# A change to a kernel

A Trainium2 kernel in raw Bass for eight cores. Each change is traced through the code before it is run; then its result is given, and at the end why.

## The inputs

From the reference program:

~~~python
kernel_name = 'mk_seq_postln_d1_jaxref_1024_42eae8'
~~~

The reference program's inputs, by name, type and shape, before any split over the cores:

~~~text
L0_attn_x: float32 [4, 4096, 1024]
L0_attn_W1_q: float32 [2048, 64]
L0_attn_W2_q: float32 [2048, 64]
L0_attn_W1_k: float32 [1024, 64]
L0_attn_W2_k: float32 [1024, 64]
L0_attn_W_v: float32 [1024, 1024]
L0_attn_b_v: float32 [1024]
L0_attn_W_o: float32 [1024, 1024]
L0_attn_b_o: float32 [1024]
L0_ffn_w_router: float32 [1024, 8]
L0_ffn_w_gate: float32 [8, 1024, 1408]
L0_ffn_w_up: float32 [8, 1024, 1408]
L0_ffn_w_down: float32 [8, 1408, 1024]
~~~

## The kernel

This version passes the check below. Parts that the changes do not touch are left out, as marked.

~~~python
from contextlib import ExitStack
import numpy as np
import ml_dtypes
import concourse.bass as bass
import concourse.mybir as mybir
from concourse.bass_utils import run_bass_kernel_spmd
F32 = mybir.dt.float32
I32 = mybir.dt.int32
U16 = mybir.dt.uint16
U32 = mybir.dt.uint32
BF16 = mybir.dt.bfloat16
AF = mybir.ActivationFunctionType
ALU = mybir.AluOpType
AX = mybir.AxisListType
B, T, D, H, DH, C6 = 4, 4096, 1024, 16, 64, 6
NKT = 32
NSLOT = 16
NG = 4
HFF = 1408
NE = 8
NHC = 11
CAP = 576
HALF = CAP // 2
SLOT_TILES = [(0, 128), (128, 128), (256, 128), (384, 128), (512, 64)]
SLOT_ROWS = NE * CAP
GU = NHC * 2 * 8 * 128
WD = NHC * D
BIG = GU + WD + 8 * NSLOT * 128
ROW = D + 8
NOWHERE = 8192.0
SCALE = float(6.0 ** -0.5)
JSIGN = [1.0, -1.0, 1.0, 1.0, -1.0, 1.0]
TILES_A = [0, 3, 4, 7, 8, 11, 12, 15, 16, 19, 20, 23, 24, 27, 28, 31]
TILES_B = [1, 2, 5, 6, 9, 10, 13, 14, 17, 18, 21, 22, 25, 26, 29, 30]
def parts(g, s):
    if s < 8 * g + 2:
        return [(s, 0, 0)]
    if s < 8 * g + 4:
        return [(s, 128, 128), (s + 4, 384, 0)]
    return [(s, 256, 0), (s + 1, 256, 256)]
def nsteps(g):
    return 8 * g + 5
def build_program():
    nc = bass.Bass("TRN2", target_bir_lowering=False)
    xt_h = nc.dram_tensor("x_t", [128, NSLOT, 8, 257], F32, kind="ExternalInput").ap()
    xq_h = nc.dram_tensor("xq", [NSLOT * 128, D], F32, kind="ExternalInput").ap()
    masks_h = nc.dram_tensor("masks", [128, NG, 8, 128], BF16, kind="ExternalInput").ap()
    ident_h = nc.dram_tensor("ident_hbm", [128, 128], F32, kind="ExternalInput").ap()
    wkq_h = nc.dram_tensor("w_kq", [128, 8, 384], F32, kind="ExternalInput").ap()
    wv_h = nc.dram_tensor("W_v", [128, 8, D], F32, kind="ExternalInput").ap()
    bvt_h = nc.dram_tensor("b_v_t", [128, 8, 128], F32, kind="ExternalInput").ap()
    signs_h = nc.dram_tensor("signs", [128, H // 2], F32, kind="ExternalInput").ap()
    wo_h = nc.dram_tensor("W_o", [D, D], F32, kind="ExternalInput").ap()
    bob_h = nc.dram_tensor("b_o_b", [128, D], F32, kind="ExternalInput").ap()
    wr_h = nc.dram_tensor("w_router", [D, NE], F32, kind="ExternalInput").ap()
    wgu_h = nc.dram_tensor("w_gate_up", [NE, 128, NHC, 2, 8, 128], F32, kind="ExternalInput").ap()
    wd_h = nc.dram_tensor("w_down", [NE, 128, NHC, D], F32, kind="ExternalInput").ap()
    tri_h = nc.dram_tensor("tri", [128, 256], BF16, kind="ExternalInput").ap()
    slot0_h = nc.dram_tensor("slot0", [128, NE], F32, kind="ExternalInput").ap()
    xs_h = nc.dram_tensor("x_slots", [SLOT_ROWS, ROW], U16, kind="Internal").ap()
    xr_h = nc.dram_tensor("x_rows", [NSLOT * 128, D], BF16, kind="Internal").ap()
    own_h = nc.dram_tensor("own_slot", [128, 5 * NE], F32, kind="ExternalInput").ap()
    tok_h = nc.dram_tensor("own_token", [128, NSLOT], F32, kind="ExternalInput").ap()
    out_h = nc.dram_tensor("out_q", [NSLOT * 128, D], F32, kind="ExternalOutput").ap()
    with ExitStack() as st0:
        sb = lambda *a: st0.enter_context(nc.sbuf_tensor(*a))
        sem = lambda n: st0.enter_context(nc.semaphore(n))
# ... lines 68 to 85 left out
        with ExitStack() as st1:
            sb1 = lambda *a: st1.enter_context(nc.sbuf_tensor(*a))
            Vb = big[:, 0:NKT * H // 2 * 3 * DH].rearrange("p (k h n) -> p k h n", k=NKT, h=H // 2)
            masks = sb1("masks_sb", [128, NG, 8, 128], BF16)
            wo_sb = sb1("wo_sb", [128, 8, D], BF16)
# ... lines 91 to 93 left out
            JLKT = sb1("JLKT", [128, NKT * 128], BF16)
            LQT = sb1("LQT", [128, NSLOT * 128], BF16)
            with ExitStack() as stA:
                phase_a(nc, stA, sem, xt_h, ident_h, wkq_h, wv_h, wr_h, tri_h, slot0_h, own_h, tok_h, signs_h, masks_h, wo_h, bob_h, bvt_h,
                        xs_h, ident, rtr_f, rtr, epsb, tri, slot0, own_slot, tok, signs, masks, wo_sb, bob, bvt, Vb, JLKT, LQT)
            with ExitStack() as stB:
                phase_b(nc, stB, sem, xq_h, masks, wo_sb, bob, bvt, attnT, signs, ident, xr_h, comb_t,
                        rtr, epsb, tri, slot0, tok, slots, most, xs_h, Vb, JLKT, LQT, moved, wgu_h, wd_h, big, wgu, wd0, gu_in, wd_in)
        fullest = nc.values_load(most[0:1, 0:1])
        with nc.If(fullest <= CAP):
            with ExitStack() as stS:
                routed_experts(nc, stS, sem, wgu_h, wd_h, out_h, xs_h, xr_h, ident, own_slot, epsb, moved, big, wgu, wd0, gu_in, wd_in)
        with nc.Else():
            with ExitStack() as stD:
                dense_experts(nc, stD, sem, wgu_h, wd_h, out_h, xr_h, ident, comb_t, epsb, moved, big, wgu, wd0, gu_in, wd_in)
    return nc
def phase_a(nc, st, sem, xt_h, ident_h, wkq_h, wv_h, wr_h, tri_h, slot0_h, own_h, tok_h, signs_h, masks_h, wo_h, bob_h, bvt_h,
            xs_h, ident, rtr_f, rtr, epsb, tri, slot0, own_slot, tok, signs, masks, wo_sb, bob, bvt, Vb, JLKT, LQT):
    sb = lambda *a: st.enter_context(nc.sbuf_tensor(*a))
    ps = lambda *a: st.enter_context(nc.psum_tensor(*a))
# ... lines 114 to 145 left out
    def v_room(kt):
        return Vb[:, kt].rearrange("p q (i d) -> p q i d", i=3)[:, :, 0:3:2, :]
    with nc.Block() as blk:
        @blk.gpsimd
        def _(g):
            def load_x(j):
                if j >= 3:
                    g.wait_ge(other, j - 2)
                g.dma_start(out=xt[j % 3][:], in_=xt_h[:, j]).then_inc(x_in[j % 3], 16)
            load_x(0)
            for c in range(4):
                part = slice(2 * c, 2 * c + 2)
                g.dma_start(out=wv[:, part, :], in_=wv_h[:, part, :]).then_inc(weights[c], 16)
                g.dma_start(out=wkq[:, part, :], in_=wkq_h[:, part, :]).then_inc(weights[c], 16)
            load_x(1)
            load_x(2)
            g.dma_start(out=ident[:], in_=ident_h).then_inc(ready, 16)
            g.dma_start(out=rtr_f[:], in_=wr_h.rearrange("(dc p) n -> p dc n", p=128)).then_inc(ready, 16)
            g.dma_start(out=tri[:], in_=tri_h).then_inc(ready, 16)
            g.dma_start(out=slot0[:], in_=slot0_h).then_inc(ready, 16)
            g.dma_start(out=signs[:], in_=signs_h).then_inc(ready, 16)
            g.dma_start(out=own_slot[:], in_=own_h).then_inc(ready, 16)
            g.dma_start(out=tok[:], in_=tok_h).then_inc(ready, 16)
            for j in range(3, NSLOT):
                load_x(j)
                if j == 4:
                    g.dma_start(out=masks[:], in_=masks_h).then_inc(late, 16)
                if 5 <= j < 9:
                    part = slice(2 * (j - 5), 2 * (j - 4))
                    g.dma_start(out=wo_sb[:, part, :],
                                in_=wo_h.rearrange("(dc p) n -> p dc n", p=128)[:, part, :]).then_inc(late, 16)
                if j == 9:
                    g.dma_start(out=bob[:], in_=bob_h).then_inc(late, 16)
                if j == 10:
                    g.dma_start(out=bvt, in_=bvt_h).then_inc(late, 16)
            g.wait_ge(ready, 16 * 7)
            g.wait_ge(late, 16 * 7)
        @blk.sync
        def _(sy):
            sy.wait_ge(zeros, 1)
            for n in range(SLOT_ROWS // 128):
                if n % 4 == 0:
                    sy.wait_ge(other, 5 + n // 4)
                sy.dma_start(out=xs_h[n * 128:(n + 1) * 128, :], in_=zrow[:].bitcast(U16)).then_inc(cleared, 16)
            sy.wait_ge(cleared, 16 * (SLOT_ROWS // 128))
        @blk.tensor
        def _(te):
            def project(j):
                x = xt[j % 3]
                k = pKQ[j % 2]
                te.wait_ge(x_in[j % 3], 16 * (j // 3 + 1))
                if j >= 1:
                    te.wait_ge(v_own, j)
                if j >= 2:
                    te.wait_ge(kq_out, j - 1)
                for dc in range(8):
                    if j == 0 and dc % 2 == 0:
                        te.wait_ge(weights[dc // 2], 32)
                    for nb in range(2):
                        te.matmul(pV[0][:, nb * 512:(nb + 1) * 512], x[:, dc, 1:129], wv[:, dc, nb * 512:(nb + 1) * 512],
                                  start=(dc == 0), stop=(dc == 7))
                    te.matmul(k[:, 0:256], x[:, dc, 1:129], wkq[:, dc, 0:256], start=(dc == 0), stop=False)
                for dc in range(8):
                    ins = te.matmul(k[:, 128:256], x[:, dc, 0:128], wkq[:, dc, 256:384], start=False, stop=(dc == 7))
                ins.then_inc(own, 1)
                if j >= 1:
                    te.wait_ge(v_other, j)
                for dc in range(8):
                    te.matmul(k[:, 256:384], x[:, dc, 129:257], wkq[:, dc, 0:128], start=(dc == 0), stop=(dc == 7))
                    for nb in range(2):
                        ins = te.matmul(pV[1][:, nb * 512:(nb + 1) * 512], x[:, dc, 129:257], wv[:, dc, nb * 512:(nb + 1) * 512],
                                        start=(dc == 0), stop=(dc == 7))
                ins.then_inc(other, 1)
            def turn(j):
                te.wait_ge(scaled, j + 1)
                if j:
                    te.wait_ge(heads_done, j)
                for t in range(3):
                    ins = te.transpose(pL[:, t, :], lsc[j % 2][:, 2 * t:2 * t + 2, :].rearrange("p a b -> p (a b)"), ident[:])
                ins.then_inc(turned, 1)
            for j in range(NSLOT):
                project(j)
                if j == 2:
                    te.wait_ge(ready, 16 * 7)
                if j >= 2:
                    turn(j - 2)
            turn(NSLOT - 2)
            turn(NSLOT - 1)
        @blk.vector
        def _(v):
# ... lines 236 to 276 left out
            v.memset(lsc[1][:], 0.0)
            v.memset(Vb[:, :, :, DH:2 * DH], 1.0)
            v.drain()
            for j in range(NSLOT):
# ... lines 281 to 291 left out
        def _(s):
            def take_kq(j):
                s.wait_ge(other, j + 1)
                if j:
                    s.wait_ge(outered, j)
                s.copy(kq[:], pKQ[j % 2][:].rearrange("p (n w i) -> p n w i", w=2, i=4))
                s.drain().then_inc(kq_out, 1)
            def take_own(j):
                s.wait_ge(own, j + 1)
                s.copy(v_room(2 * j), pV[0][:].rearrange("p (q i d) -> p q i d", i=2, d=DH))
                s.drain().then_inc(v_own, 1)
            def norm(j):
                s.wait_ge(squared, j + 1)
                if j >= 2:
                    s.wait_ge(scaled, j - 1)
                s.activation(rln[:], ssq[j % 2][:], AF.Ln)
                s.drain()
                s.activation(rnrm[j % 2][:], rln[:], AF.Exp, bias=0.0, scale=-0.5)
                s.drain().then_inc(normed, 1)
            def take_heads(j):
                s.wait_ge(turned, j + 1)
                s.copy(JLKT[:, 2 * j * 128:(2 * j + 1) * 128], pL[:, 0, :])
                s.copy(JLKT[:, (2 * j + 1) * 128:(2 * j + 2) * 128], pL[:, 2, :])
                s.copy(LQT[:, j * 128:(j + 1) * 128], pL[:, 1, :])
                s.drain().then_inc(heads_done, 1)
            for j in range(NSLOT):
                take_own(j)
                take_kq(j)
                norm(j)
                if j >= 2:
                    take_heads(j - 2)
            take_heads(NSLOT - 2)
            take_heads(NSLOT - 1)
RING = 6
RES = 3
def phase_b(nc, st, sem, xq_h, masks, wo_sb, bob, bvt, attnT, signs, ident, xr_h, comb_t,
            rtr, epsb, tri, slot0, tok, slots, most, xs_h, Vb, JLKT, LQT, moved, wgu_h, wd_h, big, wgu, wd0, gu_in, wd_in):
    sb = lambda *a: st.enter_context(nc.sbuf_tensor(*a))
    ps = lambda *a: st.enter_context(nc.psum_tensor(*a))
    LQZ = sb("LQZ", [128, 2, 512], BF16)
    PT = [sb("PT%d" % i, [128, 2, 512], BF16) for i in range(RING)]
# ... lines 333 to 361 left out
    pS = [ps("pS%d" % i, [128, 2, 512], F32) for i in range(2)]
    pAV = ps("pAV", [128, 2, 512], F32)
    pX = ps("pX", [128, D], F32)
    q_spread = sem("qs")
    score = sem("sc")
    expd = sem("exp")
    masked = sem("msk")
    av = sem("av")
    av_out = sem("avo")
    sums = sem("sms")
    inverted = sem("inv")
# ... lines 373 to 384 left out
    route = sem("rt")
    logits = sem("lgt")
    soft_in = sem("sfi")
    soft = sem("sft")
# ... lines 389 to 391 left out
    kept = sem("kpt")
    def step(g, p, s):
        return sum(8 * nsteps(i) for i in range(g)) + p * nsteps(g) + s
    def place_of(n):
        for g in range(NG):
            if n < step(g + 1, 0, 0):
                r = n - step(g, 0, 0)
                return g, r // nsteps(g), r % nsteps(g)
    def after(P):
        return step(P // 8, P % 8, nsteps(P // 8))
    def behind(n, d):
        for P in range(8 * NG):
            if n == after(P) + d:
                return P
    def diag(g, p, s):
        return 40 * g + 5 * p + s - 8 * g
    def rooms(g):
        if g < NG - 1:
            return [pX[:]] * 4
        return [pX[:]] + [b[:].rearrange("p a b -> p (a b)") for b in (pS[0], pS[1], pAV)]
    def turned(room, half):
        return room[:, half * 512:half * 512 + 512].bitcast(BF16).rearrange("p (a b) -> p a b", a=8)
    STEPS = step(NG, 0, 0)
    LAST = 8 * NG - 1
    def by_scalar(P):
        return P < 16 or P % 8 == 7
    def inversions(P):
        return sum(1 for i in range(P + 1) if by_scalar(i))
    def rest(qt):
        return res_last if qt == NSLOT - 1 else res[qt % RES][:]
    EVERY = [0, 22, 36, 50]
    SOON = dict(add=8, moments=9, deviation=10, subtract=11, split=12, turn_hi=15, turn_lo=16, take_hi=17, take_lo=18,
                router=20, logits=21)
    LATER = dict(add=8, moments=9, deviation=12, subtract=13, split=14, turn_hi=18, turn_lo=19, take_hi=20, take_lo=21,
                 router=23, logits=24)
    WORK = [None, SOON, LATER, LATER]
    def worked(n, name):
        g = place_of(n)[0]
        for qq in range(4):
            if g and n == step(g, 0, 0) + 7 + qq * EVERY[g] + WORK[g][name]:
                return qq
    def routing(n, d):
        g = place_of(n)[0]
        return g and n == step(g, 0, 0) + 7 + 3 * EVERY[g] + WORK[g]["logits"] + d
    with nc.Block() as blk:
        @blk.gpsimd
        def _(gq):
            gq.wait_ge(bias_set, 1)
            for g in range(NG):
                for qt in range(4 * g, 4 * g + 4):
                    if qt < NSLOT - 1:
                        gq.wait_ge(xq_in[qt % RES], 16 * (qt // RES + 1))
                    else:
                        gq.wait_ge(xq_last, 16)
                    gq.tensor_tensor(rest(qt), rest(qt), bob[:], ALU.add)
                    gq.drain().then_inc(resid, 1)
                if g == NG - 1:
                    gq.wait_ge(av_out, 16 * NG)
                    for hc in range(NHC):
                        gq.dma_start(out=wgu[:, hc], in_=wgu_h[0, :, hc]).then_inc(gu_in[hc], 16)
                gq.wait_ge(placed, g + 1)
                for qt in range(4 * g, 4 * g + 4):
                    for j in range(2):
                        gq.indirect_dma_start(
                            out=xs_h, out_offset=bass.IndirectOffsetOnAxis(ap=slots[:, qt, j:j + 1], axis=0),
                            in_=acc_t[:, qt % 4, :].bitcast(U16), in_offset=None,
                            bounds_check=SLOT_ROWS - 1, oob_is_err=False).then_inc(moved, 16)
        @blk.sync
        def _(sy):
            def keep(qt):
                sy.wait_ge(xf, qt + 1)
                sy.dma_start(out=xr_h[qt * 128:(qt + 1) * 128, :], in_=acc_t[:, qt % 4, 0:D]).then_inc(kept, 16)
            for qt in range(NSLOT - 1):
                if qt >= RES:
                    sy.wait_ge(xf, qt - RES + 1)
                sy.dma_start(out=rest(qt), in_=xq_h[qt * 128:(qt + 1) * 128, :]).then_inc(xq_in[qt % RES], 16)
                if qt >= RES:
                    keep(qt - RES)
            sy.wait_ge(av_out, 16 * NG)
            sy.dma_start(out=rest(NSLOT - 1), in_=xq_h[(NSLOT - 1) * 128:NSLOT * 128, :]).then_inc(xq_last, 16)
            for qt in range(NSLOT - 1 - RES, NSLOT):
                keep(qt)
            sy.wait_ge(kept, 16 * NSLOT)
        @blk.tensor
        def _(te):
            def scores(g, p, s):
                n = step(g, p, s)
                if s == 0:
                    te.wait_ge(q_spread, 8 * g + p + 1)
                if n >= 2:
                    te.wait_ge(expd, n - 1)
                for kc, off, at in parts(g, s):
                    for i in range(2):
                        half = slice(64 * i, 64 * i + 64)
                        ins = te.matmul(pS[n % 2][:, i, at:at + 512 - off], JLKT[half, kc * 128:(kc + 1) * 128],
                                        LQZ[half, p % 2, off:512], start=True, stop=True,
                                        tile_position=(64 * i, 0))
                ins.then_inc(score, 1)
            def attend(g, p, s):
                n = step(g, p, s)
                if s >= 8 * g:
                    te.wait_ge(masked, diag(g, p, s) + 1)
                else:
                    te.wait_ge(expd, n + 1)
                for i in range(2):
                    if s == 0 and n:
                        te.wait_ge(av_out, 2 * (8 * g + p) - 1 + i)
                    for kc, off, at in parts(g, s):
                        ins = te.matmul(pAV[:, i, off:512], Vb[:, kc, p, 64 * i:64 * i + 128],
                                        PT[n % RING][:, i, at:at + 512 - off],
                                        start=(kc == 0), stop=(kc == 8 * g + 5))
                ins.then_inc(av, 1)
            def due(n):
                return [m for m in (n - 4, n - 3) if m >= 0 and (place_of(m)[2] == 0) == (m == n - 4)]
            def project(g, qq, c0, c1):
                room = rooms(g)[qq]
                if c0 == 0:
                    te.wait_ge(attn_done, 8 * (g + 1))
                    if g == NG - 1:
                        te.wait_ge(av_out, 16 * NG)
                    if g < NG - 1 and qq == 0 and g:
                        te.wait_ge(placed, g)
                    if g == NG - 1 and qq == 0:
                        te.wait_ge(placed, g)
                    if g < NG - 1 and qq:
                        te.wait_ge(logits, 4 * g + qq)
                for cp in range(c0, c1):
                    for nb in range(2):
                        ins = te.matmul(room[:, nb * 512:(nb + 1) * 512], attnT[g % 2][:, cp, qq * 128:(qq + 1) * 128],
                                        wo_sb[:, cp, nb * 512:(nb + 1) * 512], start=(cp == 0), stop=(cp == 7))
                if c1 == 8:
                    ins.then_inc(wo, 1)
# ... lines 524 to 528 left out
            def turn_lo(g, qq):
                for dc in range(8):
                    ins = te.transpose(turned(rooms(g)[qq], 1)[:, dc, :], xlo_t[:, dc * 128:(dc + 1) * 128], ident[:])
                ins.then_inc(xf_t, 1)
            def router(g, qq):
                te.wait_ge(xf_td, 2 * (4 * g + qq + 1))
                room = rooms(g)[qq]
                for dc in range(8):
                    te.matmul(room[:, 0:16], xfT_t[:, dc, :], rtr[:, dc, :], start=(dc == 0), stop=False)
                for dc in range(8):
                    ins = te.matmul(room[:, 0:8], xfTlo_t[:, dc, :], rtr[:, dc, 0:8], start=False, stop=(dc == 7))
                ins.then_inc(route, 1)
            def count(g):
                te.wait_ge(picked, g + 1)
                for t in range(4):
                    te.matmul(pX[:, 8 * t:8 * t + 8], tri[:, 0:128], chosen[:, t, :], start=True, stop=False)
                    for u in range(t):
                        te.matmul(pX[:, 8 * t:8 * t + 8], tri[:, 128:256], chosen[:, u, :], start=False, stop=False)
                    ins = te.matmul(pX[:, 8 * t:8 * t + 8], tri[:, 128:256], chosen_sum[:], start=False, stop=True)
                ins.then_inc(counted, 1)
            for g in range(NG):
                for p in range(8):
                    for s in range(nsteps(g)):
                        n = step(g, p, s)
                        scores(g, p, s)
                        for m in due(n):
                            attend(*place_of(m))
                        if 3 <= n < 11:
                            dc = n - 3
                            for nb in range(2):
                                ins = te.matmul(pX[:, nb * 512:(nb + 1) * 512], bvt[:, dc, :],
                                                wo_sb[:, dc, nb * 512:(nb + 1) * 512], start=(dc == 0), stop=(dc == 7))
                            if dc == 7:
                                ins.then_inc(bias_in, 1)
                        if g:
                            o = (n - step(g, 0, 0) - 7) % EVERY[g]
                            qq = (n - step(g, 0, 0) - 7) // EVERY[g]
                            if 0 <= qq < 4 and o < 8:
                                if g == 1 and qq == 0 and o == 0:
                                    te.wait_ge(bias_set, 1)
                                project(g - 1, qq, o, o + 1)
                            if worked(n, "turn_hi") is not None:
                                turn_hi(g - 1, worked(n, "turn_hi"))
                            if worked(n, "turn_lo") is not None:
                                turn_lo(g - 1, worked(n, "turn_lo"))
                            if worked(n, "router") is not None:
                                router(g - 1, worked(n, "router"))
                            if routing(n, 5):
                                count(g - 1)
            for m in range(STEPS - 3, STEPS):
                attend(*place_of(m))
            for qq in range(3):
                project(NG - 1, qq, 0, 8)
            for qq in range(4):
                turn_hi(NG - 1, qq)
                turn_lo(NG - 1, qq)
                if qq == 0:
                    project(NG - 1, 3, 0, 8)
                router(NG - 1, qq)
            count(NG - 1)
            te.wait_ge(placed, NG)
            te.matmul(pX[:, 32:40], tri[:, 128:256], chosen_sum[:], start=True, stop=True).then_inc(counted, 1)
        @blk.scalar
        def _(s):
            def exps(n):
                s.wait_ge(score, n + 1)
                if n >= RING:
                    s.wait_ge(av, n - RING + 1)
                s.activation(PT[n % RING][:], pS[n % 2][:], AF.Exp, bias=0.0, scale=SCALE).then_inc(expd, 1)
            def invert(P):
                s.wait_ge(sums, P + 1)
                s.activation(inv[:], inv[:], AF.Ln)
                s.drain()
                s.activation(inv[:], inv[:], AF.Exp, bias=0.0, scale=-1.0)
                s.drain().then_inc(inverted, 1)
            def deviation(qt):
                s.wait_ge(var, qt + 1)
                s.activation(rln1[:], mv[:, 1:2], AF.Ln, bias=epsb[:, 0:1], scale=1.0)
                s.drain()
                s.activation(rstd1[:], rln1[:], AF.Exp, bias=0.0, scale=-0.5)
                s.drain().then_inc(rstd, 1)
            def softmax(g):
                s.wait_ge(soft_in, g + 1)
                s.activation(e8[:], l8[:], AF.Exp)
                s.drain().then_inc(soft, 1)
            for n in range(STEPS):
                g = place_of(n)[0]
                exps(n)
                P = behind(n, 4)
                if P is not None and by_scalar(P):
                    invert(P)
                if worked(n, "deviation") is not None:
                    deviation(4 * (g - 1) + worked(n, "deviation"))
                if routing(n, 2):
                    softmax(g - 1)
            def take_hi(qt):
                s.wait_ge(xf_t, 2 * qt + 1)
                s.wait_ge(route, qt)
                s.copy(xfT_t[:], turned(rooms(NG - 1)[qt % 4], 0))
                s.drain().then_inc(xf_td, 1)
            def take_lo(qt):
                s.wait_ge(xf_t, 2 * qt + 2)
                s.copy(xfTlo_t[:], turned(rooms(NG - 1)[qt % 4], 1))
                s.drain().then_inc(xf_td, 1)
            invert(LAST)
            deviation(NSLOT - 4)
            for qt in range(NSLOT - 4, NSLOT):
                if qt + 1 < NSLOT:
                    deviation(qt + 1)
                take_hi(qt)
                take_lo(qt)
            softmax(NG - 1)
        @blk.vector
        def _(v):
            def mask(g, p, s):
                n = step(g, p, s)
                d = s - 8 * g
                both = PT[n % RING]
                v.wait_ge(expd, n + 1)
                if d < 2:
                    v.tensor_mul(both[:, :, 0:128], both[:, :, 0:128],
                                 masks[:, g, d, :].unsqueeze(1).broadcast_to([128, 2, 128]))
                elif d < 4:
                    v.tensor_mul(both[:, :, 0:256], both[:, :, 0:256],
                                 masks[:, g, 2 * d - 2:2 * d, :].rearrange("p a b -> p (a b)").unsqueeze(1).broadcast_to([128, 2, 256]))
                else:
                    for i in range(2):
                        quarters = both[:, i, :].rearrange("p (k b) -> p k b", k=4)[:, 0:4:2, :]
                        v.tensor_mul(quarters, quarters, masks[:, g, 6:8, :])
                v.drain().then_inc(masked, 1)
            def spread_q(P):
                g, p = P // 8, P % 8
                if P >= 2:
                    q = P - 2
                    v.wait_ge(score, after(q))
                v.tensor_scalar(LQZ[:, p % 2, :], LQT[:, g * 512:(g + 1) * 512], signs[:, p:p + 1], None, ALU.mult)
                v.drain().then_inc(q_spread, 1)
            def take_av(P):
                v.wait_ge(av, after(P))
                for i in range(2):
                    v.tensor_copy(avs[:, i, :], pAV[:, i, :])
                    v.drain().then_inc(av_out, 1)
            def gather_sums(P):
                v.tensor_copy(inv[0:64, :], avs[64:128, 0, :])
                v.tensor_copy(inv[64:128, :], avs[0:64, 1, :])
                v.drain().then_inc(sums, 1)
            def scale_heads(P):
                g, p = P // 8, P % 8
                if by_scalar(P):
                    v.wait_ge(inverted, inversions(P))
                else:
                    v.reciprocal(inv[:], inv[:])
                    v.drain()
                if g >= 2 and p == 0:
                    v.wait_ge(wo, 4 * (g - 1))
                v.tensor_tensor(attnT[g % 2][0:64, p, :], avs[0:64, 0, :], inv[0:64, :], ALU.mult)
                v.tensor_tensor(attnT[g % 2][64:128, p, :], avs[64:128, 1, :], inv[64:128, :], ALU.mult)
                v.drain().then_inc(attn_done, 1)
# ... lines 687 to 699 left out
            def normalize(g, qq):
                subtract(g, qq)
                split(g, qq)
            def subtract(g, qq):
# ... lines 704 to 706 left out
                if qt:
                    v.wait_ge(xf_t, 2 * qt)
                if g and qq == 0:
                    v.wait_ge(moved, 16 * 8 * g)
                    v.wait_ge(kept, 16 * 4 * g)
# ... lines 712 to 731 left out
            def take_logits(g, qq):
                v.wait_ge(route, 4 * g + qq + 1)
                v.tensor_copy(lg[:, qq, :], rooms(g)[qq][:, 0:16])
                v.drain().then_inc(logits, 1)
            def each(ap):
                return ap.unsqueeze(2).broadcast_to([128, 4, NE])
            def softmax_in(g):
                v.tensor_tensor(l8[:], lg[:, :, 0:8], lg[:, :, 8:16], ALU.add)
                v.drain()
                v.reduce_max(one4[:], l8[:], axis=AX.X)
                v.drain()
                v.tensor_tensor(l8[:], l8[:], each(one4[:]), ALU.subtract)
                v.drain().then_inc(soft_in, 1)
            def choose(g):
                v.wait_ge(soft, g + 1)
                v.reduce_sum(one4[:], e8[:], axis=AX.X)
                v.drain()
                v.reciprocal(two4[:], one4[:])
                v.drain()
                v.tensor_tensor(scr[:], e8[:], each(two4[:]), ALU.mult)
                v.drain()
                for t in range(4):
                    v.max(top[:, t, :], scr[:, t, :])
                v.drain()
                v.tensor_tensor(one4[:], top[:, :, 0], top[:, :, 1], ALU.add)
                v.memset(top[:, :, 2:8], -1.0e30)
                v.drain()
                for t in range(4):
                    v.match_replace(swept[:, t, :], top[:, t, :], scr[:, t, :], -2.0e30)
                v.tensor_scalar(one4[:], one4[:], 1.0, 1e-20, ALU.mult, ALU.add)
                v.drain()
                v.tensor_single_scalar(mask8[:], swept[:], -1.0e29, ALU.is_lt)
                v.reciprocal(two4[:], one4[:])
                v.drain()
                v.tensor_copy(chosen[:], mask8[:])
                v.drain().then_inc(picked, 1)
                v.tensor_mul(pick[:], mask8[:], scr[:])
                v.drain()
                v.tensor_tensor(comb_t[:, 4 * g:4 * g + 4, :], pick[:], each(two4[:]), ALU.mult)
                v.drain()
            def place(g):
                cg = comb_t[:, 4 * g:4 * g + 4, :]
                pos = pX[:, 0:32].rearrange("p (t e) -> p t e", t=4)
                v.wait_ge(counted, g + 1)
                v.tensor_tensor(sl[:], pos, slot0[:].unsqueeze(1).broadcast_to([128, 4, NE]), ALU.add)
                v.tensor_scalar(slm[:], pos, float(CAP), 65536.0, ALU.is_ge, ALU.mult)
                v.reduce_sum(group_sum[:], chosen[:].rearrange("p t e -> p e t"), axis=AX.X)
                v.drain()
                v.tensor_add(chosen_sum[:], chosen_sum[:], group_sum[:])
                v.tensor_add(sl[:], sl[:], slm[:])
                v.drain()
                v.tensor_mul(slm[:], sl[:], mask8[:])
                v.scalar_tensor_tensor(sln[:], sl[:], -8192.0, mask8[:], ALU.add, ALU.mult)
                v.drain()
                v.tensor_reduce(one4[:], sln[:], axis=AX.X, op=ALU.min)
                v.reduce_max(two4[:], slm[:], axis=AX.X)
                v.drain()
                v.tensor_scalar(slots[:, 4 * g:4 * g + 4, 0], one4[:], 8192.0, None, ALU.add)
                v.tensor_copy(slots[:, 4 * g:4 * g + 4, 1], two4[:])
                v.tensor_tensor(sln[:], sln[:], each(one4[:]), ALU.is_equal)
                v.tensor_tensor(slm[:], slm[:], each(two4[:]), ALU.is_equal)
                v.tensor_scalar(tags[:, :, 1], one4[:], 8192.0, None, ALU.add)
                v.tensor_copy(tags[:, :, 0], tok[:, 4 * g:4 * g + 4])
                v.drain()
                v.tensor_mul(sln[:], sln[:], cg)
                v.tensor_mul(slm[:], slm[:], cg)
                v.drain()
                v.reduce_sum(tags[:, :, 2], sln[:], axis=AX.X)
                v.reduce_sum(tags[:, :, 3], slm[:], axis=AX.X)
                v.drain().then_inc(placed, 1)
            v.memset(chosen_sum[:], 0.0)
            v.drain()
            spread_q(0)
            for n in range(STEPS):
                g, p, s = place_of(n)
                if behind(n, 6) is not None:
                    scale_heads(behind(n, 6))
                if behind(n, 2) is not None:
                    take_av(behind(n, 2))
                if s >= 8 * g:
                    mask(g, p, s)
                if behind(n, 3) is not None:
                    gather_sums(behind(n, 3))
                if s == 1 and 8 * g + p < LAST:
                    spread_q(8 * g + p + 1)
                if n == 14:
                    v.wait_ge(bias_in, 1)
                    v.tensor_tensor(bob[:], pX[:], bob[:], ALU.add)
                    v.drain().then_inc(bias_set, 1)
                if worked(n, "add") is not None:
                    add_rest(g - 1, worked(n, "add"))
                if worked(n, "moments") is not None:
                    moments(g - 1, worked(n, "moments"))
                if worked(n, "subtract") is not None:
                    subtract(g - 1, worked(n, "subtract"))
                if worked(n, "split") is not None:
                    split(g - 1, worked(n, "split"))
                if worked(n, "take_hi") is not None:
                    take_hi(g - 1, worked(n, "take_hi"))
                if worked(n, "take_lo") is not None:
                    take_lo(g - 1, worked(n, "take_lo"))
                if worked(n, "logits") is not None:
                    take_logits(g - 1, worked(n, "logits"))
                if routing(n, 1):
                    softmax_in(g - 1)
                if routing(n, 3):
                    choose(g - 1)
                if routing(n, 6):
                    place(g - 1)
            take_av(LAST)
            gather_sums(LAST)
            scale_heads(LAST)
            add_rest(NG - 1, 0)
            moments(NG - 1, 0)
            for qq in range(4):
                if qq < 3:
                    add_rest(NG - 1, qq + 1)
# ... lines 849 to 862 left out
def dense_experts(nc, st, sem, wgu_h, wd_h, out_h, xr_h, ident, comb_t, epsb, moved, big, wgu, wd_sb, gu_in, wd0_in):
    sb = lambda *a: st.enter_context(nc.sbuf_tensor(*a))
    ps = lambda *a: st.enter_context(nc.psum_tensor(*a))
# ... lines 866 to 895 left out
    PER = 4 * NHC
    with nc.Block() as blk:
        @blk.gpsimd
        def _(g):
            g.wait_ge(moved, 16 * 2 * NSLOT)
            g.dma_start(out=wd_sb, in_=wd_h[0]).then_inc(wd0_in[0], 16)
            for e in range(1, NE):
                for hc in range(NHC):
                    g.wait_ge(gate, PER * (e - 1) + 4 * (hc + 1))
                    g.dma_start(out=wgu[:, hc, 0],
                                in_=wgu_h[e, :, hc, 0]).then_inc(wg_in, 16)
                    g.wait_ge(up, PER * (e - 1) + 4 * (hc + 1))
                    g.dma_start(out=wgu[:, hc, 1],
                                in_=wgu_h[e, :, hc, 1]).then_inc(wu_in, 16)
                g.wait_ge(down, NSLOT * e)
                g.dma_start(out=wd_sb, in_=wd_h[e]).then_inc(wd_in, 16)
        @blk.tensor
        def _(te):
# ... lines 914 to 921 left out
            for e in range(NE):
                if e:
                    te.wait_ge(wg_in, 16 * NHC * e)
                else:
                    for hc in range(NHC):
                        te.wait_ge(gu_in[hc], 16)
# ... lines 928 to 944 left out
                if e:
                    te.wait_ge(wd_in, 16 * e)
                else:
                    te.wait_ge(wd0_in[0], 16)
                te.wait_ge(hidden, PER * (e + 1))
# ... lines 950 to 958 left out
        def _(s):
            for e in range(NE):
                for i in range(PER):
                    n = PER * e + i
                    s.wait_ge(gate, n + 1)
                    if n >= 2:
                        s.wait_ge(hidden, n - 1)
                    s.activation(sG[n % 2][:], pG[n % 2][:], AF.Silu)
                    s.drain().then_inc(silu, 1)
            for t in range(NSLOT):
                s.wait_ge(var, t + 1)
                s.activation(rln2[:], st2[:, 1:2], AF.Ln, bias=epsb[:, 0:1], scale=1.0 / D)
                s.drain()
                s.activation(rstd2[:], rln2[:], AF.Exp, bias=0.0, scale=-0.5)
                s.drain().then_inc(rstd, 1)
        @blk.vector
        def _(v):
            for t in range(NSLOT):
                v.wait_ge(xf_t, t + 1)
                v.tensor_copy(xfT[:, :, t * 128:(t + 1) * 128], pT3[:])
                v.drain().then_inc(xfT_done, 1)
            for e in range(NE):
                for i in range(PER):
                    n = PER * e + i
                    hc, tc = i // 4, i % 4
                    v.wait_ge(silu, n + 1)
                    v.wait_ge(up, n + 1)
                    v.tensor_tensor(ht_sb[:, hc, tc * 512:(tc + 1) * 512], sG[n % 2][:], pU[n % 2][:], ALU.mult)
                    v.drain().then_inc(hidden, 1)
                for t in range(NSLOT):
                    v.wait_ge(down, NSLOT * e + t + 1)
                    if e < NE - 1:
                        v.scalar_tensor_tensor(acc_t[:, t, :], pD[:], comb_t[:, t, e:e + 1], acc_t[:, t, :],
                                               ALU.mult, ALU.add)
                        v.drain().then_inc(added, 1)
                        continue
                    v.scalar_tensor_tensor(acc_t[:, t, :], pD[:], comb_t[:, t, e:e + 1], acc_t[:, t, :],
                                           ALU.mult, ALU.add, accum_out=st2[:, 0:1])
                    v.drain().then_inc(added, 1)
                    v.tensor_scalar(st2[:, 0:1], st2[:, 0:1], 1.0 / D, None, ALU.mult)
                    v.drain()
                    v.tensor_scalar(xc2, acc_t[:, t, :], st2[:, 0:1], None, ALU.subtract)
                    v.drain()
                    v.scalar_tensor_tensor(sq2, xc2, 1.0, xc2, ALU.mult, ALU.mult, accum_out=st2[:, 1:2])
                    v.drain().then_inc(var, 1)
                    v.wait_ge(rstd, t + 1)
                    if t:
                        v.wait_ge(out_st, 16 * t)
                    v.tensor_scalar(outst[t % 2], xc2, rstd2[:, 0:1], None, ALU.mult)
                    v.drain().then_inc(out_set, 1)
        @blk.sync
        def _(sy):
            sy.wait_ge(moved, 16 * 2 * NSLOT)
            sy.dma_start(out=acc_t[:], in_=xr_h.rearrange("(t p) d -> p t d", p=128)).then_inc(acc_in, 16)
            for t in range(NSLOT):
                sy.wait_ge(out_set, t + 1)
                sy.dma_start(out=out_h[t * 128:(t + 1) * 128, :], in_=outst[t % 2]).then_inc(out_st, 16)
            sy.wait_ge(out_st, 16 * NSLOT)
ZB = 5
def routed_experts(nc, st, sem, wgu_h, wd_h, out_h, xs_h, xr_h, ident, own_slot, epsb, moved, big, wgu, wd0, gu_in, wd_in):
    sb = lambda *a: st.enter_context(nc.sbuf_tensor(*a))
    ps = lambda *a: st.enter_context(nc.psum_tensor(*a))
# ... lines 1021 to 1062 left out
    PER = 2 * NHC
    def room(e, t):
        return (10 * e + 10 + t if e < NE - 1 else 10 * e + 5 + t) % 2
    def loads(e):
        return e // 3 + (e % 3 > 0)
    def rows_stores(i, n):
        return (n - i + ZB - 1) // ZB
    def out_stores(i, n):
        return (n - i + 1) // 2 - (5 - i + 1) // 2
    with nc.Block() as blk:
        @blk.gpsimd
        def _(g):
            def load_gate_up(e, hc):
                g.dma_start(out=wgu[:, hc], in_=wgu_h[e, :, hc]).then_inc(gu_in[hc], 16)
            def load_down(e):
                g.dma_start(out=wd[e % 2], in_=wd_h[e]).then_inc(wd_in[e % 2], 16)
            def fetch_sums(e):
                g.wait_ge(indexed, e + 1)
                g.wait_ge(turned, 5 * (e + 1))
                for i in range(ZB):
                    g.wait_ge(rows_st[i], 16 * rows_stores(i, 5 * e))
                for t, (r0, nr) in enumerate(SLOT_TILES):
                    g.indirect_dma_start(
                        out=xs[e % 3][0:nr, t, 0:D], out_offset=None, in_=xr_h,
# ... lines 1087 to 1106 left out
            for e in range(NE):
                for hc in range(NHC):
                    if e + 1 < NE:
                        g.wait_ge(up, PER * e + 2 * (hc + 1))
                        load_gate_up(e + 1, hc)
                    if e and hc == 1:
                        fetch_sums(e)
                for t in range(5):
# ... lines 1115 to 1124 left out
        def _(sy):
            def load_slots(e):
                if e >= 3:
                    sy.wait_ge(summed, 5 * (e - 2))
                    sy.wait_ge(indexed, e - 2)
                sy.dma_start(out=xs[e % 3][:, 0:4, :].bitcast(U16),
                             in_=xs_h[e * CAP:e * CAP + 512, :].rearrange("(t p) d -> p t d", p=128)).then_inc(xs_in[e % 3], 16)
                sy.dma_start(out=xs[e % 3][0:64, 4, :].bitcast(U16), in_=xs_h[e * CAP + 512:(e + 1) * CAP, :]).then_inc(xs_in[e % 3], 16)
            sy.wait_ge(moved, 16 * 2 * NSLOT)
            for t, (r0, nr) in enumerate(SLOT_TILES):
                sy.dma_start(out=xs[0][0:nr, t, :].bitcast(U16), in_=xs_h[r0:r0 + nr, :]).then_inc(xs_first[t], 16)
            for t in range(5):
                sy.wait_ge(xs_first[t], 16)
            for e in range(1, NE):
                load_slots(e)
            for e in range(NE - 3, NE):
                sy.wait_ge(xs_in[e % 3], 32 * loads(e))
        @blk.tensor
        def _(te):
            def turn(e, t):
                r0, nr = SLOT_TILES[t]
                u = t if e == 0 else 10 * e - 5 + t
                if e:
                    te.wait_ge(xs_in[e % 3], 32 * loads(e))
                else:
                    te.wait_ge(xs_first[t], 16)
                if t >= 2:
# ... lines 1152 to 1161 left out
            for e in range(NE):
                te.wait_ge(xsT_done, 5 * (e + 1) if e else 3)
                for hc in range(NHC):
                    te.wait_ge(gu_in[hc], 16 * (e + 1))
                    for hf in range(2):
                        if e == 0 and hc == 0 and hf == 1:
                            te.wait_ge(xsT_done, 5)
                        n = PER * e + 2 * hc + hf
# ... lines 1170 to 1181 left out
                        ins.then_inc(up, 1)
                    if hc >= 2 and hc % 2 == 0 and e + 1 < NE:
                        turn(e + 1, hc // 2 - 1)
                te.wait_ge(wd_in[e % 2], 16 * (e // 2 + 1))
                te.wait_ge(hidden, PER * (e + 1))
                for t, (r0, nr) in enumerate(SLOT_TILES):
                    k = 5 * e + t
                    if t >= 2:
                        te.wait_ge(summed, k - 1)
                    elif e < NE - 1:
                        te.wait_ge(xsT_done, 5 * (e + 2))
                    else:
                        te.wait_ge(summed, 5 * e)
                    for hc in range(NHC):
                        for nb in range(2):
                            if t < 4:
                                ins = te.matmul(pD[room(e, t)][:, nb * 512:(nb + 1) * 512], ht[:, hc, r0:r0 + nr],
                                                wd[e % 2][:, hc, nb * 512:(nb + 1) * 512], start=(hc == 0), stop=(hc == NHC - 1))
                            else:
                                ins = te.matmul(pD[room(e, t)][64 * nb:64 * nb + 64, nb * 512:(nb + 1) * 512], ht[:, hc, r0:r0 + nr],
                                                wd[e % 2][:, hc, nb * 512:(nb + 1) * 512], start=(hc == 0), stop=(hc == NHC - 1),
# ... lines 1203 to 1205 left out
        def _(s):
            def take_turned(e, t):
                r0, nr = SLOT_TILES[t]
                u = t if e == 0 else 10 * e - 5 + t
                s.wait_ge(turned, 5 * e + t + 1)
                s.copy(xsT[e % 2][:, :, r0:r0 + nr], pDT[u % 2][:, :, 0:nr])
                s.drain().then_inc(xsT_done, 1)
            def finish(e, t):
                k, nr = 5 * e + t, SLOT_TILES[t][1]
                b = k % 2
                s.wait_ge(summed, k + 1)
                if e:
                    s.activation(zsq[0:nr, :], z[b][0:nr, :], AF.Square, bias=zst[0:nr, b, 0:1], scale=1.0,
                                 accum_out=zst[0:nr, b, 1:2])
                    s.drain()
                    s.activation(zln[0:nr, :], zst[0:nr, b, 1:2], AF.Ln, bias=epsb[0:nr, 0:1], scale=1.0 / D)
                    s.drain()
                    s.activation(zrstd[0:nr, b:b + 1], zln[0:nr, :], AF.Exp, bias=0.0, scale=-0.5)
                    s.drain().then_inc(rstd, 1)
                if e < NE - 1:
                    if k >= ZB:
                        s.wait_ge(rows_st[k % ZB], 16 * (k // ZB))
                    s.copy(zb[k % ZB][0:nr, :], z[b][0:nr, :])
                    s.drain().then_inc(rounded, 1)
            for t in range(5):
                take_turned(0, t)
            for e in range(NE):
                for hc in range(NHC):
                    for hf in range(2):
                        n = PER * e + 2 * hc + hf
                        s.wait_ge(gate, n + 1)
                        if n >= 2:
                            s.wait_ge(hidden, n - 1)
                        s.activation(sg[n % 2][:], pG[n % 2][:, 0:HALF], AF.Silu)
                        s.drain().then_inc(silu, 1)
                    if hc >= 2 and hc % 2 == 0 and e + 1 < NE:
                        take_turned(e + 1, hc // 2 - 1)
                    if e and hc == 0:
                        finish(e - 1, 4)
                for t in range(4):
                    finish(e, t)
            finish(NE - 1, 4)
# ... lines 1248 to 1359 left out
        for half in (0, 64):
# ... lines 1361 to 1368 left out
    before = np.arange(128)[:, None] < np.arange(128)[None, :]
# ... lines 1370 to 1379 left out
        tiles = TILES_A if v_ == 0 else TILES_B
# ... lines 1381 to 1398 left out
        tiles = TILES_A if v_ == 0 else TILES_B
# ... lines 1400 to 1404 left out
~~~

## The check

Each version is built for the chip and then run in the instruction-level simulator with its race detector on. The run must end, and the outputs must be finite and agree with the reference within bounds. A version can fail by a data race, a semaphore race, a deadlock, NaN or inf, wrong values, a read of memory that it has not written, or a refusal by the build. The simulator fills memory that was never written with NaN and refuses most reads of bytes that still belong to an earlier tile.

## Change 1, to the kernel above

~~~diff
--- before.py
+++ after.py
@@ -413,6 +413,13 @@
         return room[:, half * 512:half * 512 + 512].bitcast(BF16).rearrange("p (a b) -> p a b", a=8)
     STEPS = step(NG, 0, 0)
     LAST = 8 * NG - 1
+    def meets(m):
+        return m + 3 + (place_of(m)[2] == 0)
+    HALVES = [sorted((m, n - meets(m)) for m in range(max(0, n - 6), min(n, STEPS)) if meets(m) in (n - 1, n))
+              for n in range(STEPS + 4)]
+    ORDER = {half: i + 1 for i, half in enumerate(sum(HALVES, []))}
+    def halves_through(m, second=1):
+        return ORDER[m, second]
     def by_scalar(P):
         return P < 16 or P % 8 == 7
     def inversions(P):
@@ -428,11 +435,11 @@
     def worked(n, name):
         g = place_of(n)[0]
         for qq in range(4):
-            if g and n == step(g, 0, 0) + 7 + qq * EVERY[g] + WORK[g][name]:
+            if g and n == step(g, 0, 0) + 8 + qq * EVERY[g] + WORK[g][name]:
                 return qq
     def routing(n, d):
         g = place_of(n)[0]
-        return g and n == step(g, 0, 0) + 7 + 3 * EVERY[g] + WORK[g]["logits"] + d
+        return g and n == step(g, 0, 0) + 8 + 3 * EVERY[g] + WORK[g]["logits"] + d
     with nc.Block() as blk:
         @blk.gpsimd
         def _(gq):
@@ -487,22 +494,30 @@
                                         LQZ[half, p % 2, off:512], start=True, stop=True,
                                         tile_position=(64 * i, 0))
                 ins.then_inc(score, 1)
-            def attend(g, p, s):
-                n = step(g, p, s)
-                if s >= 8 * g:
-                    te.wait_ge(masked, diag(g, p, s) + 1)
-                else:
-                    te.wait_ge(expd, n + 1)
-                for i in range(2):
-                    if s == 0 and n:
-                        te.wait_ge(av_out, 2 * (8 * g + p) - 1 + i)
-                    for kc, off, at in parts(g, s):
-                        ins = te.matmul(pAV[:, i, off:512], Vb[:, kc, p, 64 * i:64 * i + 128],
-                                        PT[n % RING][:, i, at:at + 512 - off],
-                                        start=(kc == 0), stop=(kc == 8 * g + 5))
+            def half_product(m, second, alone):
+                g, p, s = place_of(m)
+                c = (meets(m) + second) % 2
+                if not second:
+                    if s >= 8 * g:
+                        te.wait_ge(masked, diag(g, p, s) + 1)
+                    else:
+                        te.wait_ge(expd, m + 1)
+                if alone and halves_through(m, second) > 1:
+                    te.wait_ge(av, halves_through(m, second) - 1)
+                for kc, off, at in parts(g, s):
+                    for h in range(2):
+                        i = (c + h) % 2
+                        half = slice(64 * h, 64 * h + 64)
+                        if kc == 0 and not second and m:
+                            te.wait_ge(av_out, 2 * (8 * g + p) - 1 + i)
+                        ins = te.matmul(pAV[:, i, off:512], Vb[half, kc, p, 64 * i:64 * i + 128],
+                                        PT[m % RING][half, i, at:at + 512 - off],
+                                        start=(kc == 0 and not second), stop=(kc == 8 * g + 5 and bool(second)),
+                                        tile_position=(64 * h, 0))
                 ins.then_inc(av, 1)
-            def due(n):
-                return [m for m in (n - 4, n - 3) if m >= 0 and (place_of(m)[2] == 0) == (m == n - 4)]
+            def products(n):
+                for k, (m, second) in enumerate(HALVES[n]):
+                    half_product(m, second, k == 0)
             def project(g, qq, c0, c1):
                 room = rooms(g)[qq]
                 if c0 == 0:
@@ -551,8 +566,7 @@
                     for s in range(nsteps(g)):
                         n = step(g, p, s)
                         scores(g, p, s)
-                        for m in due(n):
-                            attend(*place_of(m))
+                        products(n)
                         if 3 <= n < 11:
                             dc = n - 3
                             for nb in range(2):
@@ -561,8 +575,8 @@
                             if dc == 7:
                                 ins.then_inc(bias_in, 1)
                         if g:
-                            o = (n - step(g, 0, 0) - 7) % EVERY[g]
-                            qq = (n - step(g, 0, 0) - 7) // EVERY[g]
+                            o = (n - step(g, 0, 0) - 8) % EVERY[g]
+                            qq = (n - step(g, 0, 0) - 8) // EVERY[g]
                             if 0 <= qq < 4 and o < 8:
                                 if g == 1 and qq == 0 and o == 0:
                                     te.wait_ge(bias_set, 1)
@@ -573,10 +587,10 @@
                                 turn_lo(g - 1, worked(n, "turn_lo"))
                             if worked(n, "router") is not None:
                                 router(g - 1, worked(n, "router"))
-                            if routing(n, 5):
+                            if routing(n, 6):
                                 count(g - 1)
-            for m in range(STEPS - 3, STEPS):
-                attend(*place_of(m))
+            for n in range(STEPS, len(HALVES)):
+                products(n)
             for qq in range(3):
                 project(NG - 1, qq, 0, 8)
             for qq in range(4):
@@ -593,7 +607,7 @@
             def exps(n):
                 s.wait_ge(score, n + 1)
                 if n >= RING:
-                    s.wait_ge(av, n - RING + 1)
+                    s.wait_ge(av, halves_through(n - RING))
                 s.activation(PT[n % RING][:], pS[n % 2][:], AF.Exp, bias=0.0, scale=SCALE).then_inc(expd, 1)
             def invert(P):
                 s.wait_ge(sums, P + 1)
@@ -614,7 +628,7 @@
             for n in range(STEPS):
                 g = place_of(n)[0]
                 exps(n)
-                P = behind(n, 4)
+                P = behind(n, 5)
                 if P is not None and by_scalar(P):
                     invert(P)
                 if worked(n, "deviation") is not None:
@@ -664,7 +678,7 @@
                 v.tensor_scalar(LQZ[:, p % 2, :], LQT[:, g * 512:(g + 1) * 512], signs[:, p:p + 1], None, ALU.mult)
                 v.drain().then_inc(q_spread, 1)
             def take_av(P):
-                v.wait_ge(av, after(P))
+                v.wait_ge(av, halves_through(after(P) - 1))
                 for i in range(2):
                     v.tensor_copy(avs[:, i, :], pAV[:, i, :])
                     v.drain().then_inc(av_out, 1)
@@ -804,14 +818,13 @@
             spread_q(0)
             for n in range(STEPS):
                 g, p, s = place_of(n)
-                if behind(n, 6) is not None:
-                    scale_heads(behind(n, 6))
-                if behind(n, 2) is not None:
-                    take_av(behind(n, 2))
+                if behind(n, 7) is not None:
+                    scale_heads(behind(n, 7))
+                if behind(n, 3) is not None:
+                    take_av(behind(n, 3))
+                    gather_sums(behind(n, 3))
                 if s >= 8 * g:
                     mask(g, p, s)
-                if behind(n, 3) is not None:
-                    gather_sums(behind(n, 3))
                 if s == 1 and 8 * g + p < LAST:
                     spread_q(8 * g + p + 1)
                 if n == 14:
@@ -836,7 +849,7 @@
                     softmax_in(g - 1)
                 if routing(n, 3):
                     choose(g - 1)
-                if routing(n, 6):
+                if routing(n, 7):
                     place(g - 1)
             take_av(LAST)
             gather_sums(LAST)
~~~

### Trace

1. The hunks, in order.
- Adds `meets`, `HALVES`, `ORDER`, `halves_through`: Python tables that number the increments of `av`.
- `worked` and `routing`: offset 7 becomes 8.
- `attend` and `due` become `half_product` and `products`. Each K=128 product into `pAV[:, i]` becomes two K=64 matmuls on row tiles (0,0) and (64,0). Touches both `pAV` banks, `Vb`, `PT`, `masked`, `expd`, `av`, `av_out`.
- TensorE loop: `products(n)`, projection offset 8, `count` at `routing(n, 6)`, tail over n = STEPS to STEPS+3.
- `exps` waits `av >= halves_through(n - RING)`; `invert` moves to `behind(n, 5)`.
- `take_av` waits `halves_through(after(P) - 1)`.
- VectorE loop: `scale_heads` at 7, `take_av` and `gather_sums` at 3, `place` at `routing(n, 7)`.

2. The tables, by hand. nsteps is 5, 13, 21, 29; groups start at 0, 40, 144, 312; STEPS = 544. For g=0, meets(0..6) = 4, 4, 5, 6, 7, 9, 9.
- HALVES[4] = (0,0),(1,0); [5] = (0,1),(1,1),(2,0); [6] = (2,1),(3,0); [7] = (3,1),(4,0); [8] = (4,1); [9] = (5,0),(6,0).
- ORDER runs 1 to 10 for pair 0, then (5,0) = 11. TensorE issues in that order with one `av` increment per half.
- The range starts at n-6 and the oldest member is n-5. `place_of` sees only m < STEPS.
- Last: m = 543 has s = 28, meets 546, second half at n = 547 = STEPS+3, inside `len(HALVES)` = 548.

3. Coverage. With `c = (meets(m) + second) % 2` and `i = (c + h) % 2`, step m=0 gives first half (h0→bank 0, h1→bank 1) and second half (h0→bank 1, h1→bank 0). All four (h, i) pairs occur once. Operands `Vb[half, ...]` and `PT[half, i, ...]` start at partition 64h, matching `tile_position=(64 * h, 0)`. The output covers 128 partitions from 0 and at most 512 columns, as `scores` also uses 64-row tiles.

4. Accumulation flags. `start=(kc == 0 and not second)`: kc = 0 occurs only at s = 0, off 0, and its first half writes each bank once over 512 columns. So each bank gets one clearing matmul, sorted first in its list. `stop` is true for kc = 8g+5 in the second half. For g=0, s=4, the parts are kc 4 and 5, so the last write of each bank is (4,1), kc 5, with stop set. The part with kc = 8g+6, 8g+7 occurs at s = 8g+2, 8g+3, earlier. One group per bank, closed once.

5. Can two row tiles write one bank together? The Trainium skill, PSUM — Partial Sum Buffer, states that different row tiles writing one bank × quadrant at once collide and that software must synchronise them.
- For a first half, c = meets % 2 = n % 2. For a second half, meets = n-1, so c = n % 2 too. Within one n every half maps row tile h to the same bank (n+h) % 2, across several parts as well.
- The mapping flips from n to n+1. The first half of each list has `alone` true and, in every list after the one at n=4, executes `te.wait_ge(av, halves_through(m, second) - 1)`. At n=5, (0,1) has order 3 and waits av ≥ 2, the completion of (1,0). At n=8, (4,1) waits 9; at n=9, (5,0) waits 10. At n=547 the last half waits 1087.
- The increment sits on the half's last matmul. The Trainium skill, TensorE: Matmul & The Clock Gate, states that matmuls end in program order, so it covers the earlier ones.
- Every flip is behind that wait.

6. The ring `PT`. `exps(n)` overwrites `PT[n % 6]` after the second half of n-6. For n=6 it waits av ≥ 3, issued at TensorE step 5. The latest second half of m is at step m+5 = n-1. `scores(n)` waits `expd >= n-1`, that is exps(n-2), whose `av` need was issued by step n-3. The first half of m waits `masked` or `expd >= m+1` at step m+3 or later; the second half follows that wait on the same queue. No cycle forms here.

7. Handing `pAV` over. A = after(P). `take_av(P)` waits for (A-1, 1), issued at TensorE step A+3, and sits at VectorE step A+3. For P=0: av ≥ 10, at step 8.
- The next pair's first half, at step A+4, waits `av_out >= 2(8g+p) - 1 + i` before the write to bank i: 1 for bank 0, 2 for bank 1 at pair 1. With c = 1 (meets(5) = 9) bank 1 comes first and waits 2, which covers both copies.
- VectorE before `take_av(0)` has done masks through n=7 and `spread_q(2)` at n=6. TensorE step 8 needs nothing later from VectorE: (4,1) has no mask wait.
- `mask(8)` follows `take_av`; TensorE needs it for (8,0) at step 11.

8. `avs` and `inv`, tightest at g=0. For P=0: take and gather at 8, `invert` on ScalarE after exps(10), `scale_heads(0)` at 12, `take_av(1)` at 13.
- `gather_sums` reads `avs` after the drains in `take_av`. The next overwrite of `avs` and `inv` follows the drain in `scale_heads`.
- exps(10) needs scores(10): `q_spread >= 3` (VectorE 6) and TensorE step 9, which needs `av_out` 2 and masks 5, 6. All precede `scale_heads(0)`.
- `invert(0)` waits `sums >= 1` from VectorE step 8.
- Last pairs: P=30 is handled at 518 and 522. P=31 has A = 544 and is served by the tail calls.

9. The projection shift. At g=1, `scale_heads(7)` is at VectorE 47 and `project(0,0,0,1)` at TensorE 48 waits `attn_done >= 8`. `invert(7)` follows exps(45). TensorE step 48 first runs scores(48) and products needing exps(46) and exps(45), neither held by VectorE steps past 47. The next tile's project at 48+22 = 70 waits `logits >= 1`, made at VectorE 48+21 = 69. All `worked` offsets move together on the three engines. The bodies of `add_rest`, `moments`, `split`, VectorE's `take_hi`, `take_lo` and `turn_hi` are left out.

10. Routing positions. R = base + 8 + 3·EVERY + logits.
- g=1: R = 135; softmax_in 136, softmax 137, choose 138, count 141, place 142 ≤ 143.
- g=2: R = 284, place 291 < 312. g=3: R = 494, place 501 < 544.
- All fall inside their group, so each fires once. `count` writes `pX` after `picked`, which follows `take_logits` of the fourth tile on VectorE. `place` waits `counted`.
- `take_av` at 134 (pair ending at 131) and `scale_heads` at 138 are met by TensorE step 134 and `invert` after exps(136), which follows no wait on later VectorE work.
- `scale_heads(16)` waits `wo >= 4`, reached at TensorE step 121.

11. Tail. TensorE runs products 544 to 547, then `project(3, 0)` waits `attn_done >= 32` and `av_out >= 64` before reusing `pS` and `pAV`. `take_av(31)` waits av ≥ 1088 = 2·544, the final increment. GpSimd's load into `wgu` waits `av_out >= 64`, after the last `Vb` read.

12. Weighing. No allocation changes, sums are the same terms in a different order, and no wait cycle appeared. The riskiest new access is the write to a `pAV` bank by the other row tile when the parity flips, closed by `te.wait_ge(av, halves_through(m, second) - 1)`. The remaining risk lies in the tighter cross-engine schedule around the omitted bodies. The version is expected to pass.

Verdict before the run: it passes the check (chance of passing: 82 in 100).

### Result

The version passed the check. It also gave the right result on a Trainium2 chip.

## Why change 1 passed

A near version failed with a data race:

~~~text
PsumBankConflict: PSUM bank conflict (core 0): PE WRITE(pAV) and the earlier PE WRITE(pAV) both use PSUM bank 5, partitions 0-31, and nothing orders them: the earlier instruction is PE instruction #964 and engine PE is only synchronized with PE instructions through #952. PSUM collision: two Tensor Engine matmuls from different row tiles (stationary operands at SBUF partitions 64 and 0, tiling mode 64x128) write the same PSUM bank quadrant (partitions 0-127 and 0-127) without ordering. The PE array runs different row tiles of one tiling mode concurrently; on trn2 this is NRT error 1004 (PSUM_COLLISION) at 4 or more fp32 columns per matmul and silently wrong sums at 1-2 columns.
[cut]
~~~

From that version to this one (the hunks that bear on the fault; 9 others are left out):

~~~diff
--- before.py
+++ after.py
@@ -414,4 +414,11 @@
     STEPS = step(NG, 0, 0)
     LAST = 8 * NG - 1
+    def meets(m):
+        return m + 3 + (place_of(m)[2] == 0)
+    HALVES = [sorted((m, n - meets(m)) for m in range(max(0, n - 6), min(n, STEPS)) if meets(m) in (n - 1, n))
+              for n in range(STEPS + 4)]
+    ORDER = {half: i + 1 for i, half in enumerate(sum(HALVES, []))}
+    def halves_through(m, second=1):
+        return ORDER[m, second]
     def by_scalar(P):
         return P < 16 or P % 8 == 7
@@ -488,24 +495,28 @@
                                         tile_position=(64 * i, 0))
                 ins.then_inc(score, 1)
-            def attend(g, p, s):
-                n = step(g, p, s)
-                if s >= 8 * g:
-                    te.wait_ge(masked, diag(g, p, s) + 1)
-                else:
-                    te.wait_ge(expd, n + 1)
+            def half_product(m, second, alone):
+                g, p, s = place_of(m)
+                c = (meets(m) + second) % 2
+                if not second:
+                    if s >= 8 * g:
+                        te.wait_ge(masked, diag(g, p, s) + 1)
+                    else:
+                        te.wait_ge(expd, m + 1)
+                if alone and halves_through(m, second) > 1:
+                    te.wait_ge(av, halves_through(m, second) - 1)
                 for kc, off, at in parts(g, s):
-                    for c in range(2):
-                        for h in range(2):
-                            i = (c + h) % 2
-                            half = slice(64 * h, 64 * h + 64)
-                            if kc == 0 and c == 0 and n:
-                                te.wait_ge(av_out, 2 * (8 * g + p) - 1 + i)
-                            ins = te.matmul(pAV[:, i, off:512], Vb[half, kc, p, 64 * i:64 * i + 128],
-                                            PT[n % RING][half, i, at:at + 512 - off],
-                                            start=(kc == 0 and c == 0), stop=(kc == 8 * g + 5 and c == 1),
-                                            tile_position=(64 * h, 0))
+                    for h in range(2):
+                        i = (c + h) % 2
+                        half = slice(64 * h, 64 * h + 64)
+                        if kc == 0 and not second and m:
+                            te.wait_ge(av_out, 2 * (8 * g + p) - 1 + i)
+                        ins = te.matmul(pAV[:, i, off:512], Vb[half, kc, p, 64 * i:64 * i + 128],
+                                        PT[m % RING][half, i, at:at + 512 - off],
+                                        start=(kc == 0 and not second), stop=(kc == 8 * g + 5 and bool(second)),
+                                        tile_position=(64 * h, 0))
                 ins.then_inc(av, 1)
-            def due(n):
-                return [m for m in (n - 4, n - 3) if m >= 0 and (place_of(m)[2] == 0) == (m == n - 4)]
+            def products(n):
+                for k, (m, second) in enumerate(HALVES[n]):
+                    half_product(m, second, k == 0)
             def project(g, qq, c0, c1):
                 room = rooms(g)[qq]
~~~

The weak place is `pAV`, where each bank takes matmuls from both row tiles. The rule is in the Trainium skill, PSUM — Partial Sum Buffer, and the message agrees with it: different row tiles run concurrently, so queue order does not keep their writes to one bank quadrant apart.

The near version ran `for c in range(2)` around `for h in range(2)` with `i = (c + h) % 2`. Each bank was therefore written from partition 0 and from partition 64 with no wait on `av` between them. The message names two PE writes of `pAV` in bank 5 with stationary operands at 64 and 0. The likely pair is c=0, h=1 and c=1, h=0, both into `pAV[:, 1]`.

The same matmul stands in the passing version, protected by two lines. `c = (meets(m) + second) % 2` equals n % 2 for every entry of `HALVES[n]`, so within one list each row tile keeps one bank. Where the parity flips, the list's first entry runs `te.wait_ge(av, halves_through(m, second) - 1)`, which waits for the last half of the previous list: (0,1) has order 3 and waits for 2. The increment sits on that half's last matmul, and the skill states that matmuls complete in program order. The chip run gave the right result; no chip run of the near version is shown.

The trace in hindsight. Step 5 decided it: it named the row-tile collision, showed c = n % 2 for both halves, and closed each flip with the `av` wait, the hazard on which the near version failed. Step 9 set aside the left-out bodies of `add_rest`, `moments`, `split`, `turn_hi` and VectorE's `take_hi` and `take_lo`, and step 12 kept them as its open doubt. The pass settles that doubt for the checked run: the shifted schedule raised no race and no deadlock.

To carry over. When a change splits a matmul into row tiles that accumulate into shared PSUM banks, list which row tile writes which bank in TensorE issue order. At every point where a bank passes to the other row tile of one tiling mode, check that TensorE has an explicit drain or a wait that shows the earlier tile's matmul complete, such as one on a semaphore incremented by that matmul or a later one.
